# A change to a kernel

A Trainium2 kernel in raw Bass. Each change is traced through the code before it is run; then its result is given, and at the end why.

## The inputs

From the reference program:

~~~python
kernel_name = 'mk_hybrid_d1_jaxref_r8_a42d21'
~~~

The reference program's inputs, by name, type and shape:

~~~text
L0_attn_a_u: float32 [16, 256, 128]
L0_attn_a_W_in: float32 [548, 128]
L0_attn_a_conv_w: float32 [288, 1, 4]
L0_attn_a_conv_b: float32 [288]
L0_attn_a_dt_bias: float32 [4]
L0_attn_a_A_log: float32 [4]
L0_attn_a_D: float32 [4]
L0_attn_a_norm_w: float32 [256]
L0_attn_a_W_out: float32 [128, 256]
L0_attn_b_Win: float32 [512, 128]
L0_attn_b_A_log: float32 [256, 16]
L0_attn_b_WB: float32 [16, 128]
L0_attn_b_WC: float32 [16, 128]
L0_attn_b_Wdt: float32 [256, 128]
L0_attn_b_bdt: float32 [256]
L0_attn_b_dt_bias: float32 [256]
L0_attn_b_gamma: float32 [256]
L0_attn_b_beta: float32 [256]
L0_attn_b_Wout: float32 [128, 256]
L0_ffn_wqkv: float32 [2, 128, 1536]
L0_ffn_q_scale: float32 [2, 64]
L0_ffn_k_scale: float32 [2, 64]
L0_ffn_wo: float32 [2, 512, 128]
L0_ffn_ln_g: float32 [2, 128]
L0_ffn_ln_b: float32 [2, 128]
L0_ffn_w1: float32 [2, 128, 682]
L0_ffn_b1: float32 [2, 682]
L0_ffn_w2: float32 [2, 341, 128]
L0_ffn_b2: float32 [2, 128]
~~~

## The kernel

This version passes the check below. Parts that the changes do not touch are left out, as marked.

~~~python
import numpy as np
import concourse.bass as bass
from concourse import mybir
from contextlib import ExitStack
D, SEQ, BATCH = 128, 256, 16
NT = 2 * SEQ
PAIRS = BATCH // 2
NTOK = BATCH * SEQ
HEADS, DH, WINDOW, DEPTH = 8, 64, 64, 2
INNER = HEADS * DH
HID = 341
HID_TILES = [(0, 128), (128, 128), (256, HID - 256)]
DI = 256
NS = 16
# ... lines 15 to 35 left out
REST, N_REST = layout(
    [("rotary", 2 * 4 * DH)]
    + [(f"{name}{l}", n) for l in range(DEPTH) for name, n in LAYER]
    + [("b_win", 4 * 128), ("b_wbc", 32), ("b_wdt", 2 * 128), ("b_alog", 2 * NS), ("b_bdt", 2), ("b_dtb", 2),
       ("b_gamma", 2), ("b_beta", 2), ("b_wout", 2 * 128)])
BF, N_BF = layout([("ident16", 128), ("band", 256), ("causal", 384), ("sel", 32 * 128)])
def program(nc, x_in, first_in, rest_in, bf_in, out):
# ... lines 43 to 45 left out
    with ctx:
        def sb(name, shape, dt=f32):
            return ctx.enter_context(nc.sbuf_tensor(name, shape, dt))
        def sem(name):
            return ctx.enter_context(nc.semaphore(name))
# ... lines 51 to 66 left out
        def shared(phase, shape):
            at = used.get(phase, 0)
            n = int(np.prod(shape[1:]))
            used[phase] = at + n
            assert used[phase] <= ARENA
            a = arena[0:shape[0], at:at + n]
            if len(shape) == 3:
                a = a.rearrange("p (a b) -> p a b", a=shape[1])
            if len(shape) == 4:
                a = a.rearrange("p (a b c) -> p a b c", a=shape[1], b=shape[2])
            return a
        psum = ctx.enter_context(nc.psum_tensor("psum", [128, 8, 512], f32))
        bank = [psum[:, k, :] for k in range(8)]
        STAT = bank[7]
        XC = sb("XC", [128, NT])
        CEN = sb("CEN", [128, NT])
        LSQ = sb("LSQ", [128, NT])
        LLOG = LRS = LSQ
        LRS2 = sb("LRS2", [128, NT])
        CEN2 = sb("CEN2", [128, NT])
        LSQ2 = sb("LSQ2", [128, NT])
# ... lines 88 to 101 left out
        sg_bias = sb("sg_bias", [128, 2 * NS])
        th_bias = sb("th_bias", [128, 2 * NS])
        dt_bias_b = sb("dt_bias_b", [128, 2])
# ... lines 105 to 114 left out
        ZS = shared("ssd", [128, 2, NT])
        Y = shared("ssd", [128, 2, NT])
        YS = shared("ssd", [128, 2, NT])
        used["mamba"] = used["ssd"]
        ZA = [ZS, shared("ssd", [128, 2, NT])]
        XA = [shared("ssd", [128, 2, NT]) for _ in range(2)]
        BA = [shared("ssd", [NS, NT]) for _ in range(2)]
        CA = [shared("ssd", [NS, NT]) for _ in range(2)]
        sp = sb("sp", [128, 8, 16])
        adt = sb("adt", [128, 2, 16])
        SEG_BANK, Y_BANK, CB_BANK, X_BANK = (bank[0], bank[1]), (bank[2], bank[3]), bank[4], (bank[6], bank[5])
        convW = shared("ssd", [128, CONV, 304])
        XN = shared("ssd", [128, 2, SEQ + CONV - 1])
        AM = shared("ssd", [128, 2, 3, 128])
        LM = shared("ssd", [128, 2, 384])
        MM = shared("ssd", [128, 2, 384])
        XT = [shared("ssd", [128, 4, DI]) for _ in range(2)]
# ... lines 132 to 155 left out
        SLOTS = DEPTH * PAIRS
        R = shared("layers", [128, NTOK])
        QKT = [shared("layers", [128, 8, NT]) for _ in range(2)]
        VT = [shared("layers", [128, 6, INNER]) for _ in range(2)]
        OT = [shared("layers", [128, 4, NT]) for _ in range(2)]
        HA = sb("HA", [128, NT])
        HF = sb("HF", [128, NT])
        HN = sb("HN", [128, NT])
        SQN = shared("layers", [128, 2, INNER])
        CQ = shared("layers", [128, 2, INNER])
# ... lines 166 to 173 left out
        PT = shared("layers", [128, 2, 512])
        GE = shared("layers", [128, 3, NT])
        S_BANK, P_BANK, O_BANK = (bank[0], bank[1]), (bank[2], bank[3]), bank[4]
        QK_BANK, T_BANK = bank[5], bank[6]
        HID_BANK = ((T_BANK, STAT, T_BANK), (STAT, T_BANK, STAT))
# ... lines 179 to 217 left out
        DEEP = 4
        ZM = [ZS, shared("mamba", [128, 2, NT])]
        XI = shared("mamba", [128, 2, NT])
        AV = shared("mamba", [128, 2, NT])
        WV = shared("mamba", [128, 2, NT])
        LV = shared("mamba", [128, 2, NT])
        PV = shared("mamba", [128, 2, NT])
        U = [shared("mamba", [128, 2, NT]) for _ in range(2)]
        LD = [shared("mamba", [128, 2, NT]) for _ in range(2)]
        BR = shared("mamba", [96, NT])
        BS = [sb(f"BS{k}", [96, NT], bf16) for k in range(2)]
        RG = shared("mamba", [128, DEEP, NT])
# ... lines 230 to 249 stand in the diff
        m_in = sem("m_in")
        m_zp = sem("m_zp")
        m_zg = sem("m_zg")
        m_zs = sem("m_zs")
        m_vp = sem("m_vp")
        m_abs = sem("m_abs")
        m_exp = sem("m_exp")
        m_w = sem("m_w")
        m_lost = sem("m_lost")
        m_ln = sem("m_ln")
        m_max = sem("m_max")
# ... lines 261 to 268 left out
        m_bs = sem("m_bs")
        m_bd = sem("m_bd")
# ... lines 271 to 282 left out
        LN_M = PAIRS
        class Slot:
            def __init__(self, eng, ph, i, j, last=None):
                self.eng, self.ph, self.i, self.j = eng, ph, i, j
# ... lines 287 to 290 left out
                self.outer = last + 2 < PAIRS
# ... lines 292 to 296 left out
            def layer(self, m):
                assert (self.j + m) // PAIRS == (self.last + m) // PAIRS
                return (self.j + m) // PAIRS
            def tokens(self, m):
                at = (self.j + m) % PAIRS * NT
                return bass.ds(self.i * (2 * NT) + at, NT) if self.looped else slice(at, at + NT)
            def wait_ge(self, semaphore, per, n, slot=0):
                self.count(semaphore, 2 * per, per * (SLOTS * self.ph + self.j + slot) + n)
            def wait_pair(self, semaphore, slot):
                self.count(semaphore, 2, PAIRS * self.ph + (self.j + slot) % PAIRS + 1)
# ... lines 307 to 316 left out
        def passes(eng, ph, slot):
            for n in (-2, -1, 0, 1):
                slot(Slot(eng, ph, 0, n))
            with eng.Fori(0, 2) as i:
                for j in (2, 3):
                    slot(Slot(eng, ph, i, j, j + 2))
            for n in range(6, PAIRS + 1):
                slot(Slot(eng, ph, 0, n))
            with eng.Fori(0, PAIRS // 2 - 1) as i:
                for j in (PAIRS + 1, PAIRS + 2):
                    slot(Slot(eng, ph, i, j, j + PAIRS - 4))
            for n in (SLOTS - 1, SLOTS):
                slot(Slot(eng, ph, 0, n))
        class Turn:
            def __init__(self, eng, i, j):
                self.eng, self.i, self.j = eng, i, j
                self.looped = not isinstance(i, int)
                self.states = 0 <= j < PAIRS
                self.before = 1 <= j
                self.after = j < PAIRS - 1
            def wait_ge(self, semaphore, per, n, pair=0):
                const = per * (self.j + pair) + n
                if self.looped:
                    assert const > 0
                    self.eng.wait_ge(semaphore, self.i * (2 * per) + const)
                elif const > 0:
                    self.eng.wait_ge(semaphore, const)
            def tokens(self, m):
                at = (self.j + m) * NT
                return bass.ds(self.i * (2 * NT) + at, NT) if self.looped else slice(at, at + NT)
        def pairs(eng, turn):
            turn(Turn(eng, 0, -1))
            turn(Turn(eng, 0, 0))
            with eng.Fori(0, PAIRS // 2 - 1) as i:
                for j in (1, 2):
                    turn(Turn(eng, i, j))
            turn(Turn(eng, 0, PAIRS - 1))
            turn(Turn(eng, 0, PAIRS))
# ... lines 355 to 361 left out
        def _(sp_):
            sp_.dma_start(first[:, :], first_in).then_inc(in_first, 16)
            sp_.dma_start(X[:, :], x_in).then_inc(in_x, 16)
            sp_.dma_start(tabs16[:, :], bf_in).then_inc(in_first, 16)
            sp_.dma_start(rest[:, :], rest_in).then_inc(in_rest, 16)
            def mixed_values(k, b):
                v = VT[k.side(1)]
                k.wait_ge(f_v, 4, 2 * b + 2, slot=1)
                sp_.dma_start(v[0:64, 4 + b, :], v[0:64, 2 * b + 1, :]).then_inc(f_vm[b], 16)
                sp_.dma_start(v[64:128, 4 + b, :], v[64:128, 2 * b, :]).then_inc(f_vm[b], 16)
            def sp_slot(k):
                if k.pre:
                    mixed_values(k, 0)
                    mixed_values(k, 1)
# ... lines 376 to 383 stand in the diff
            pool.wait_ge(in_first, 32)
            def pool_heads(t):
                if not t.states:
                    return
                t.wait_ge(a_adt, 1, 1)
                for q in range(8):
                    b, h = divmod(q, SSD_HEADS)
                    t.wait_ge(a_seg, 8, q - 1)
                    a = adt[:, t.j % 2, :].rearrange("p (b t h) -> p b t h", b=2, t=2)[:, b, :, h:h + 1]
                    nc.gpsimd.tensor_tensor(AM[:, q % 2, 0:2, :], F("strict").rearrange("p (t s) -> p t s", t=2),
                                            a.to_broadcast([128, 2, 128]), ALU.mult)
                    nc.gpsimd.tensor_tensor(AM[:, q % 2, 2, :], F("ones"), a[:, 1, :].to_broadcast([128, 128]),
                                            ALU.mult).then_inc(a_am, 1)
            pairs(pool, pool_heads)
            def rotated(k, m, n):
                k.wait_ge(f_prod, 8, n + 1, slot=m)
                nc.gpsimd.tensor_tensor(CQ[:, n % 2, :], CQ[:, n % 2, :], SQN[:, n % 2, :], ALU.add).then_inc(f_rope, 1)
            def scaled(k, m, n):
# ... lines 402 to 404 left out
                nc.gpsimd.tensor_tensor(heads, heads, SC[:, n % 2, :].unsqueeze(2).to_broadcast([128, HEADS, DH]),
                                        ALU.mult).then_inc(f_qk, 1)
            def proportions(k, m, g):
# ... lines 408 to 410 left out
                nc.gpsimd.tensor_tensor(p, p, RS[:, s, :, :].rearrange("p r t -> p (r t)").unsqueeze(2).to_broadcast([128, 4, 128]),
                                        ALU.mult).then_inc(f_rp, 1)
            def pool_slot(k):
                for g in range(8):
                    if item(k, 4 * g, 2):
                        rotated(k, *item(k, 4 * g, 2))
                    if k.heads(g + 1):
                        proportions(k, *k.heads(g + 1))
                    if item(k, 4 * g, 2):
                        scaled(k, *item(k, 4 * g, 2))
            def layers_pool(ph):
                passes(pool, ph, pool_slot)
            pool.wait_ge(a_x, PAIRS)
# ... lines 424 to 433 stand in the diff
                        t.wait_ge(m_rg, STEPS, k + 1)
                        t.wait_ge(m_vb, STEPS, k + 1 - DEEP)
                        if k == 0:
                            t.wait_ge(m_u, 1, 1)
                        nc.gpsimd.tensor_tensor(WU[:, k % DEEP, :], RG[:, k % DEEP, :], U[t.j % 2][:, k % 2, :],
                                                ALU.mult).then_inc(m_wu, 1)
                        if k % 2 == 0 and k >= 4:
                            odd_times_c(t, k // 2 - 2)
                    if not t.after:
                        continue
                    if k == 16:
# ... lines 445 to 447 left out
                    if k == 18:
                        t.wait_ge(m_l1p, 1, 1, pair=1)
                        t.wait_ge(m_max, 2, 2, pair=1)
                        nc.gpsimd.tensor_tensor(LV[:, :, :], LV[:, :, :], PV[:, :, :], ALU.add).then_inc(m_dt, 1)
                    if k == 21:
                        t.wait_ge(m_dt, 1, 1, pair=1)
                        t.wait_ge(m_xi, 2, 2, pair=1)
                        t.wait_ge(m_wu, STEPS, STEPS, pair=-1)
                        nc.gpsimd.tensor_tensor(U[(t.j + 1) % 2][:, :, :], LV[:, :, :], XI[:, :, :], ALU.mult).then_inc(m_u, 1)
                if t.states:
                    odd_times_c(t, NS - 2)
                    odd_times_c(t, NS - 1)
            pairs(pool, pool_turn)
            pool.wait_ge(m_x, PAIRS)
            layers_pool(1)
        @block.tensor
        def _(pe):
# ... lines 465 to 499 left out
            def a_pe_beginning(t, h):
# ... lines 501 to 526 left out
                elif h == 12:
                    t.wait_ge(a_act, 6, 2, pair=1)
                    t.wait_ge(a_x, 1, 1, pair=-1)
                    for half, dst in enumerate((X_BANK[1], STAT)):
                        mm(dst, F("a_win", 128 * half, 128 * half + 128), XN[:, :, 3:3 + SEQ],
                           start=True, stop=True).then_inc(a_z, 1)
                elif h in (14, 15):
                    part = h - 14
                    t.wait_ge(a_act, 6, (4, 5)[part], pair=1)
                    for tt in (2 * part, 2 * part + 1):
                        for k in range(2):
                            at = 256 * (tt % 2) + 128 * k
                            last = nc.tensor.transpose(X_BANK[part][:, at:at + 128],
                                                       XA[(t.j + 1) % 2][:, k, 128 * tt:128 * tt + 128], F("ident"))
                    last.then_inc(a_xtp, 1)
            def a_pe_ending(t, h):
                if h in (3, 4):
                    half = h - 3
                    t.wait_ge(a_ysq, 2, half + 1, pair=-1)
                    if half == 0 and t.states:
                        t.wait_ge(a_act, 6, 6)
                    last = mm(STAT, F("mean256"), YS[:, half, :], start=half == 0, stop=half == 1)
                    if half:
                        last.then_inc(a_ms, 1)
                elif h in (8, 9):
# ... lines 552 to 554 left out
                    last = mm(STAT, F("a_wout", 128 * half, 128 * half + 128), Y[:, half, :], start=half == 0, stop=half == 1)
                    if half:
                        last.then_inc(a_out, 1)
            def a_pe_turn(t):
                for h in range(16):
                    if t.states and h % 2 == 0:
# ... lines 561 to 571 left out
                    if t.states and h % 2 and h >= 3:
                        head_out(t, (h - 3) // 2)
                if t.states:
# ... lines 575 to 577 left out
            pe.wait_ge(a_x, PAIRS)
            for l in range(DEPTH):
                for g in range(2):
                    for m, (at, size) in enumerate(HID_TILES):
                        mm(bank[0][0:size, 8 * l + 3 * g + m:8 * l + 3 * g + m + 1],
                           W(f"w1{l}", HID * g + at, HID * g + at + size), W(f"lb{l}"), start=True, stop=True)
            for k in range(2):
                last = mm(bank[0][:, 16:17], W("b_wout", 128 * k, 128 * k + 128), W("b_beta", k, k + 1),
# ... lines 586 to 630 left out
            def out_projection(k, half):
# ... lines 632 to 636 left out
                for j in (2 * half, 2 * half + 1):
                    last = mm(STAT, W(f"wo{l}", 128 * j, 128 * j + 128), OT[k.side(-1)][:, j, :], start=j == 0, stop=j == 3)
                if half:
                    last.then_inc(f_at, 1)
            def inner_mean(k):
                k.wait_ge(inner.ready, 1, 1, slot=-1)
                mm(STAT, F("mean128"), HF[:, :], start=True, stop=True).then_inc(inner.mean, 1)
            def inner_var(k):
                k.wait_ge(inner.sq, 1, 1, slot=-1)
                mm(STAT, F("mean128"), LSQ[:, :], start=True, stop=True).then_inc(inner.var, 1)
# ... lines 647 to 670 left out
            def down_projection(k, m):
                size = HID_TILES[m][1]
                k.wait_ge(f_ga, 3, max(m, 1) + 1, slot=-1)
                last = mm(STAT, W(f"w2{k.layer(-1)}", 128 * m, 128 * m + 128, p=size), GE[0:size, m, :],
# ... lines 675 to 677 left out
            def outer_mean(k):
# ... lines 679 to 682 left out
                mm(STAT, F("mean128"), XC[:, :], start=True, stop=True).then_inc(outer.mean, 1)
            def outer_var(k):
                k.wait_pair(outer.sq, 2)
                mm(STAT, F("mean128"), LSQ2[:, :], start=True, stop=True).then_inc(outer.var, 1)
            def project(k, m, n):
                tt, part = divmod(n, 2)
# ... lines 689 to 691 left out
                mm(QK_BANK, HA[:, 128 * tt:128 * tt + 128],
                   W(f"wqkv{k.layer(m)}", INNER * part, INNER * part + INNER), start=True, stop=True).then_inc(f_pj, 1)
# ... lines 694 to 704 left out
            def to_features(k, m, n):
                part = n % 2
# ... lines 707 to 722 left out
                for c in range(4):
                    last = nc.tensor.transpose(T_BANK[:, 128 * c:128 * c + 128],
                                               CQ[:, part, 128 * c:128 * c + 128], F("ident"))
# ... lines 726 to 762 left out
                    if k.heads(g):
                        flip(k, *k.heads(g))
                    for h in range(4 * g, 4 * g + 4):
                        pe_dense(k, h)
            def layers_pe(ph):
                passes(pe, ph, pe_slot)
            layers_pe(0)
            def spread(t, s, column, dst, done):
                mm(dst, T16("sel", 128 * column, 128 * column + 128, p=96), BS[t.j % 2][:, :],
                   start=True, stop=True).then_inc(done, 1)
            def spread_b(t, k):
                t.wait_ge(m_hs, STEPS, k - 1)
# ... lines 775 to 783 stand in the diff
                    last.then_inc(done, 1)
            def pe_ending(t, k):
                if k in (1, 2):
                    t.wait_ge(m_g, 2, k, pair=-1)
                    half_sum(k - 1, lambda half: F("mean256"), Y, m_mean)
                elif k in (5, 6):
                    t.wait_ge(m_sq, 2, k - 4, pair=-1)
                    t.wait_ge(m_cen, 2, 2, pair=-1)
                    half_sum(k - 5, lambda half: F("mean256"), YS, m_var)
                elif k in (13, 14):
                    t.wait_ge(m_n, 2, k - 12, pair=-1)
                    if t.after and k == 13:
                        t.wait_ge(m_abs, 2, 2, pair=1)
                        t.wait_ge(m_max, 2, 2, pair=1)
                    half_sum(k - 13, lambda half: W("b_wout", 128 * half, 128 * half + 128), Y, m_out)
            def pe_beginning(t, k):
                if k == 1:
                    t.wait_ge(m_in, 1, 1, pair=1)
                    t.wait_ge(m_zs, 2, 2)
                    mm(SIDE, F("mean128"), XC[:, :], start=True, stop=True).then_inc(ln_mean, 1)
                elif k == 4:
                    pe_wait_ln(t, ln_sq)
                    mm(SIDE, F("mean128"), LSQ[:, :], start=True, stop=True).then_inc(ln_var, 1)
                elif k in (9, 10):
# ... lines 808 to 812 left out
                    mm((SIDE, STAT)[half], W("b_wdt", 128 * half, 128 * half + 128), HN[:, :],
                       start=True, stop=True).then_inc(m_vp, 1)
                elif k in (13, 15):
                    half = (k - 13) // 2
                    if half:
                        t.wait_ge(m_xi, 2, 1, pair=1)
                    else:
                        t.wait_ge(m_abs, 2, 1, pair=1)
                        t.wait_ge(m_max, 2, 1, pair=1)
                    mm(SIDE, W("b_win", 128 * half, 128 * half + 128), HN[:, :], start=True, stop=True).then_inc(m_xp, 1)
                elif k == 17:
                    t.wait_ge(m_xi, 2, 2, pair=1)
                    mm(SIDE[0:32, :], W("b_wbc"), HN[:, :], start=True, stop=True).then_inc(m_bp, 1)
# ... lines 826 to 831 stand in the diff
                if k < 2:
                    t.wait_ge(m_g, 2, k + 1, pair=-1)
                mm(ACC_BANK[k % 2], F("ident"), PC[:, k % DEEP, :], start=k < 2, stop=k >= STEPS - 2).then_inc(m_acc, 1)
            def pe_wait_ln(t, semaphore):
                t.wait_ge(semaphore, 1, LN_M + 1, pair=1)
# ... lines 837 to 851 stand in the diff
                        pe_beginning(t, k)
                    if t.states and k >= 2:
                        accumulate(t, k - 2)
                if t.states:
                    accumulate(t, STEPS - 2)
                    accumulate(t, STEPS - 1)
            pairs(pe, pe_turn)
            layers_pe(1)
        @block.scalar
        def _(act):
            A = nc.scalar.activation
            EXP_LN = "natural_log_exp_and_others"
# ... lines 864 to 867 left out
            def a_act_ending(t, h):
# ... lines 869 to 872 left out
                elif h == 6:
                    t.wait_ge(a_ms, 1, 1, pair=-1)
                    A(LRS2[:, :], STAT, ACT.Ln, bias=eps_col[:, :]).then_inc(a_log, 1)
                    t.wait_ge(a_log, 1, 1, pair=-1)
                    A(LRS2[:, :], LRS2[:, :], ACT.Exp, scale=-0.5).then_inc(a_rs, 1)
            def a_act_beginning(t, h):
# ... lines 879 to 882 left out
                elif h == 4:
                    t.wait_ge(ln_var, 1, 1, pair=1)
                    A(LLOG[:, :], X_BANK[1], ACT.Ln, bias=eps_col[:, :]).then_inc(ln_log, 1)
# ... lines 886 to 892 left out
                elif h == 10:
                    t.wait_ge(a_spd, 2, 2, pair=1)
                    A(sp[:, 4, :], sp[:, 3, :], ACT.Ln).then_inc(a_sp, 1)
                    for k in range(2):
                        t.wait_ge(a_z, 5, k + 1, pair=1)
                        A(XA[side][:, k, :], X_BANK[k], ACT.Silu, bias=F("a_convb", k, k + 1)).then_inc(a_act, 1)
                    nc.scalar.preload_act_table_set(EXP_LN)
                elif h == 13:
                    for k, dst in enumerate((BA, CA)):
                        t.wait_ge(a_z, 5, 3, pair=1)
                        rows = slice(32 * k, 32 * k + NS)
                        A(dst[side][:, :], X_BANK[0][rows, :], ACT.Silu, bias=F("a_convb_bc")[rows, :]).then_inc(a_act, 1)
                    for k in range(2):
                        t.wait_ge(a_z, 5, k + 4, pair=1)
                        A(ZA[side][:, k, :], (X_BANK[1], STAT)[k], ACT.Silu).then_inc(a_act, 1)
                    nc.scalar.preload_act_table_set(EXP_LN)
            def a_act_turn(t):
                for h in range(16):
                    if t.states and h % 2 == 0:
# ... lines 912 to 922 left out
            def exponentials(k, m, g, r):
                p, s = P[:, 2 * (g % 2) + r, :], g % 2
                k.wait_ge(f_nb, 16, 2 * g + r + 1, slot=m)
                A(p[:, 0:128], p[:, 0:128], ACT.Exp, bias=NB[:, s, r, 0:1], scale=-1.0, accum_out=LS[:, s, r, 0:1])
                A(p[:, 128:256], p[:, 128:256], ACT.Exp, bias=NB[:, s, r, 1:2], scale=-1.0,
                  accum_out=LS[:, s, r, 1:2]).then_inc(f_exp, 1)
            def flipped(k, m, g):
                k.wait_ge(f_pv, 8, g - 1, slot=m)
                k.wait_ge(f_ptp, 8, g + 1, slot=m)
                A(PT[:, g % 2, :], P_BANK[g % 2], ACT.Copy).then_inc(f_pta, 1)
# ... lines 933 to 935 left out
            def inverse_root(norm, wait, variance, root):
                wait(norm.var)
                A(root, variance, ACT.Ln, bias=eps_col[:, :]).then_inc(norm.log, 1)
                wait(norm.log)
                A(root, root, ACT.Exp, scale=-0.5).then_inc(norm.rs, 1)
            def gelus(k):
                for m, (at, size) in enumerate(HID_TILES):
                    k.wait_ge(f_g, 3, m + 1, slot=-1)
                    A(GE[0:size, m, :], HID_BANK[1][m][0:size, :], ACT.Gelu,
                      bias=b1f[0:size, k.layer(-1), 3 + m:4 + m]).then_inc(f_ge, 1)
# ... lines 946 to 950 left out
            def values(k, tt):
                k.wait_ge(f_vp, 4, tt + 1, slot=1)
                A(VT[k.side(1)][:, tt, :], T_BANK, ACT.Copy).then_inc(f_v, 1)
            def norms(k, m, n):
                k.wait_ge(f_ss, 8, n + 1, slot=m)
                A(SL[:, n % 2, :], SS[:, n % 2, :], ACT.Ln, bias=floor_col[:, :], scale=SS_SCALE).then_inc(f_sl, 1)
                k.wait_ge(f_sl, 8, n + 1, slot=m)
                A(SR[:, n % 2, :], SL[:, n % 2, :], ACT.Exp, bias=unscale_col[:, :], scale=-0.5).then_inc(f_sr, 1)
            def features(k, m, n):
                tt, part = divmod(n, 2)
                k.wait_ge(f_xp, 8, n + 1, slot=m)
                A(QKT[k.side(m)][:, 4 * part:4 * part + 4, 128 * tt:128 * tt + 128],
                  T_BANK.rearrange("p (c t) -> p c t", t=128), ACT.Copy).then_inc(f_qkt, 1)
            def act_dense(k, h):
# ... lines 965 to 970 left out
                if k.outer and h == 5:
                    inverse_root(outer, outer_at, STAT, LSQ2[:, :])
                if k.post and h == 12:
                    square_centred(inner, inner_at, CEN[:, :], LSQ[:, :])
                if k.post and h == 14:
                    inverse_root(inner, inner_at, STAT, LSQ[:, :])
# ... lines 977 to 997 left out
            def layers_act(ph):
                nc.scalar.preload_act_table_set(EXP_LN)
                passes(act, ph, act_slot)
            layers_act(0)
            SIG_TANH = "sigmoid_and_others"
            def act_ending(t, k):
# ... lines 1004 to 1007 left out
                elif k == 10:
                    t.wait_ge(m_var, 1, 1, pair=-1)
                    A(LRS2[:, :], STAT, ACT.Ln, bias=eps_col[:, :]).then_inc(m_log, 1)
                    t.wait_ge(m_log, 1, 1, pair=-1)
                    A(LRS2[:, :], LRS2[:, :], ACT.Exp, scale=-0.5).then_inc(m_rs, 1)
            def act_beginning(t, k):
                if k == 5:
                    t.wait_ge(ln_cen, 1, LN_M + 1, pair=1)
                    A(LSQ[:, :], CEN[:, :], ACT.Square).then_inc(ln_sq, 1)
                elif k == 10:
                    t.wait_ge(ln_var, 1, LN_M + 1, pair=1)
                    A(LLOG[:, :], SIDE, ACT.Ln, bias=eps_col[:, :]).then_inc(ln_log, 1)
                    t.wait_ge(ln_log, 1, LN_M + 1, pair=1)
                    A(LRS[:, :], LLOG[:, :], ACT.Exp, scale=-0.5).then_inc(ln_rs, 1)
                elif k == 14:
                    nc.scalar.preload_act_table_set(EXP_LN)
                    t.wait_ge(m_dc, 1, 1)
                    t.wait_ge(m_u, 1, 1)
# ... lines 1026 to 1031 stand in the diff
                    A(LV[:, :, :], WV[:, :, :], ACT.Ln).then_inc(m_ln, 1)
                    nc.scalar.preload_act_table_set(SIG_TANH)
                elif k in (17, 19):
                    half = (k - 17) // 2
                    t.wait_ge(m_xp, 2, half + 1, pair=1)
                    A(XI[:, half, :], SIDE, ACT.Copy).then_inc(m_xi, 1)
# ... lines 1038 to 1045 stand in the diff
                    A(BS[(t.j + 1) % 2][32 * part:32 * part + 32, :], BR[32 * part:32 * part + 32, :],
                      ACT.Copy).then_inc(m_bs, 1)
                if k in (24, 27):
                    half = (k - 24) // 3
                    t.wait_ge(m_zp, 2, half + 1, pair=1)
                    A(ZM[(t.j + 1) % 2][:, half, :], SIDE, ACT.Sigmoid).then_inc(m_zg, 1)
                if k == 24:
                    nc.scalar.preload_act_table_set(EXP_LN)
# ... lines 1054 to 1063 stand in the diff
                        c = NS * (k % 2) + k // 2
                        d = LD[t.j % 2][:, k % 2, :]
                        if k == 0:
                            t.wait_ge(m_ld, 1, 1)
                        t.wait_ge(m_wu, STEPS, k + 1 - DEEP)
                        A(RG[:, k % DEEP, :], d, ACT.Sigmoid, bias=sg_bias[:, c:c + 1], scale=-1.0).then_inc(m_rg, 1)
                        t.wait_ge(m_hs, STEPS, k + 1 - DEEP)
# ... lines 1071 to 1078 stand in the diff
                        act_ending(t, k)
                    if t.after:
# ... lines 1081 to 1088 stand in the diff
        @block.vector
        def _(dve):
            v = nc.vector
            TT, TS, STT = v.tensor_tensor, v.tensor_scalar, v.scalar_tensor_tensor
            v.memset(eps_col[:, :], EPS)
            v.memset(floor_col[:, :], SS_FLOOR)
            v.memset(unscale_col[:, :], LN_UNSCALE)
            v.memset(XN[:, :, 0:CONV - 1], 0.0)
            v.memset(HA[:, :], 0.0)
            v.memset(HF[:, :], 0.0)
            v.memset(P[:, :, :], 0.0)
            dve.wait_ge(in_first, 32)
            dve.wait_ge(pre_aexp, 1)
            for c in range(CONV):
                TT(convW[:, c, 0:272], F("a_win", 256, 528), F("a_convw", 288 * c, 288 * c + 272), ALU.mult)
                TT(convW[:, c, 288:304], F("a_win", 528, 544), F("a_convw", 288 * c + 272, 288 * c + 288), ALU.mult)
                v.memset(convW[:, c, 272:288], 0.0)
            for k in range(2):
                last = TS(F("a_wout", 128 * k, 128 * k + 128), F("a_wout", 128 * k, 128 * k + 128),
                          F("a_normw", k, k + 1), None, ALU.mult)
# ... lines 1109 to 1111 left out
            def a_dve_ending(t, h):
                if h == 0:
                    t.wait_ge(a_y, 8, 8, pair=-1)
                    for k in range(2):
                        STT(Y[:, k, :], XA[(t.j - 1) % 2][:, k, :], F("a_d", k, k + 1), Y_BANK[k], ALU.mult, ALU.add).then_inc(a_yd, 1)
                elif h == 1:
                    for k in range(2):
                        t.wait_ge(a_yd, 2, k + 1, pair=-1)
                        TT(Y[:, k, :], Y[:, k, :], ZA[(t.j - 1) % 2][:, k, :], ALU.mult).then_inc(a_yg, 1)
                elif h == 7:
                    t.wait_ge(a_rs, 1, 1, pair=-1)
                    for k in range(2):
                        t.wait_ge(a_yg, 2, k + 1, pair=-1)
                        TT(Y[:, k, :], Y[:, k, :], LRS2[:, :], ALU.mult).then_inc(a_yn, 1)
                elif h == 10:
                    xs = X[:, t.tokens(-1)]
                    t.wait_ge(a_out, 1, 1, pair=-1)
                    TT(xs, xs, STAT, ALU.add).then_inc(a_x, 1)
            def a_dve_beginning(t, h):
                side = (t.j + 1) % 2
                if h == 0:
                    t.wait_ge(ln_cen, 1, 1)
                    TS(XC[:, :], X[:, t.tokens(1)], 1.0, None, ALU.mult).then_inc(ln_in, 1)
                elif h == 1:
                    t.wait_ge(ln_mean, 1, 1, pair=1)
                    t.wait_ge(ln_in, 1, 1, pair=1)
                    TT(CEN[:, :], XC[:, :], X_BANK[1], ALU.subtract).then_inc(ln_cen, 1)
                elif h == 5:
# ... lines 1140 to 1142 left out
                    TT(XN[:, :, CONV - 1:], pair(CEN), pair(LRS), ALU.mult).then_inc(ln_out, 1)
                elif h == 7:
                    t.wait_ge(a_dt, 1, 1, pair=1)
                    TT(sp[:, 0, :], X_BANK[1][:, 0:16], F("a_dtb"), ALU.add).then_inc(a_spd, 1)
                elif h == 9:
                    t.wait_ge(a_sp, 3, 2, pair=1)
                    TS(sp[:, 3, :], sp[:, 2, :], 1.0, None, ALU.add).then_inc(a_spd, 1)
                elif h == 11:
                    t.wait_ge(a_spd, 2, 2, pair=1)
                    STT(sp[:, 5, :], sp[:, 3, :], -1.0, sp[:, 2, :], ALU.add, ALU.subtract).then_inc(a_adt1, 1)
                    t.wait_ge(a_adt1, 3, 1, pair=1)
                    t.wait_ge(a_sp, 3, 3, pair=1)
                    TT(sp[:, 6, :], sp[:, 4, :], sp[:, 5, :], ALU.subtract).then_inc(a_adt1, 1)
                    t.wait_ge(a_adt1, 3, 2, pair=1)
                    STT(sp[:, 7, :], sp[:, 0, :], 0.0, sp[:, 6, :], ALU.max, ALU.add).then_inc(a_adt1, 1)
                    t.wait_ge(a_adt1, 3, 3, pair=1)
                    STT(adt[:, side, :], sp[:, 7, :], -1.0, a_exp[:, :], ALU.mult, ALU.mult).then_inc(a_adt, 1)
                elif h == 15:
                    for tt in range(4):
                        t.wait_ge(a_xtp, 2, tt // 2 + 1, pair=1)
                        at = 256 * (tt % 2)
                        TT(XT[side][:, tt, :].rearrange("p (h d) -> p h d", h=SSD_HEADS),
                           X_BANK[tt // 2][:, at:at + 256].rearrange("p (h d) -> p h d", h=SSD_HEADS),
                           sp[:, 7, 4 * tt:4 * tt + 4].unsqueeze(2).to_broadcast([128, SSD_HEADS, DH]), ALU.mult).then_inc(a_xt, 1)
            def a_dve_turn(t):
                for h in range(16):
                    if t.states and h % 2 == 0:
# ... lines 1170 to 1173 left out
                        TT(MM[:, q % 2, :], LM[:, q % 2, :], CB_BANK[:, 0:384], ALU.mult).then_inc(a_mm, 1)
# ... lines 1175 to 1179 left out
            dve.wait_ge(a_x, PAIRS)
            dve.wait_ge(in_rest, 16)
            dve.wait_ge(pre_ps, 1)
            for l in range(DEPTH):
                for g in range(2):
                    for m, (at, size) in enumerate(HID_TILES):
                        c = 3 * g + m
                        TT(b1f[0:size, l, c:c + 1], bank[0][0:size, 8 * l + c:8 * l + c + 1],
                           W(f"b1{l}", c, c + 1, p=size), ALU.add)
                TS(W(f"w1{l}"), W(f"w1{l}"), W(f"lg{l}"), None, ALU.mult)
                for t in range(2):
                    TT(tab[:, l, t, :, :].rearrange("p a d -> p (a d)"), W("rotary", 4 * DH * t, 4 * DH * t + 4 * DH),
                       W(f"qks{l}"), ALU.mult)
            v.tensor_copy(out_bias_b[:, :], bank[0][:, 16:17])
            for k in range(2):
                TS(W("b_wout", 128 * k, 128 * k + 128), W("b_wout", 128 * k, 128 * k + 128), W("b_gamma", k, k + 1),
                   None, ALU.mult)
            TT(dt_bias_b[:, :], W("b_bdt"), W("b_dtb"), ALU.add)
            TS(sg_bias[:, :], W("b_alog"), -1.0, float(np.log(2.0)), ALU.mult, ALU.add)
            TS(th_bias[:, :], W("b_alog"), -0.5, float(0.5 * np.log(2.0)), ALU.mult, ALU.add).then_inc(pre_b, 1)
            dve.wait_ge(pre_b, 1)
            dve.wait_ge(a_x, PAIRS)
            def shifted(src, dst, done):
                TS(dst[0:64, :], src[0:64, :], 1.0, None, ALU.mult)
                TS(dst[64:128, :].rearrange("p (b t) -> p b t", b=2)[:, :, 1:],
                   src[64:128, :].rearrange("p (b t) -> p b t", b=2)[:, :, 0:SEQ - 1], 1.0, None, ALU.mult).then_inc(done, 1)
            def maxima(k, m, g, r):
                p, s = P[:, 2 * (g % 2) + r, :], g % 2
                v.tensor_tensor_reduce(p[:, 0:128], S_BANK[r][:, 0:128], T16("band", 0, 128), -1.0, 3e38,
                                       ALU.add, ALU.min, NB[:, s, r, 0:1])
                v.tensor_tensor_reduce(p[:, 128:256], S_BANK[r][:, 128:256], T16("band", 128, 256), -1.0, 3e38,
                                       ALU.add, ALU.min, NB[:, s, r, 1:2]).then_inc(f_nb, 1)
# ... lines 1212 to 1226 left out
            def after_attention(k):
                r = R[:, k.tokens(-1)]
                k.wait_ge(f_at, 1, 1, slot=-1)
                TT(r, r, STAT, ALU.add).then_inc(f_r1, 1)
                k.wait_ge(f_r1, 1, 1, slot=-1)
                shifted(r, HF, inner.ready)
            def centre(norm, wait, src, mean, dst):
                wait(norm.mean)
                TT(dst, src, mean, ALU.subtract).then_inc(norm.cen, 1)
            def normalise(norm, wait, centred, root, dst):
                wait(norm.rs)
                wait(norm.cen)
                TT(dst, centred, root, ALU.mult).then_inc(norm.out, 1)
            def gated(k, m):
                size = HID_TILES[m][1]
                k.wait_ge(f_a, 3, m + 1, slot=-1)
                STT(GE[0:size, m, :], HID_BANK[0][m][0:size, :], b1f[0:size, k.layer(-1), m:m + 1],
                    GE[0:size, m, :], ALU.add, ALU.mult).then_inc(f_ga, 1)
            def after_feed_forward(k):
                r = R[:, k.tokens(-1)]
                k.wait_ge(f_ff, 1, 1, slot=-1)
                STT(r, STAT, W(f"b2{k.layer(-1)}"), r, ALU.add, ALU.add).then_inc(f_r2, 1)
                if k.layer(-1) == DEPTH - 1:
                    k.wait_ge(f_r2, 1, 1, slot=-1)
                    xs = X[:, k.tokens(-1)]
                    TT(xs, xs, r, ALU.add).then_inc(f_x, 1)
            def begin_slot(k):
                if k.layer(1):
                    k.wait_ge(f_r2, 1, 1, slot=1 - PAIRS)
# ... lines 1256 to 1260 left out
            def products(k, m, n):
                tt, part = divmod(n, 2)
# ... lines 1263 to 1267 left out
                TT(CQ[:, part, :].rearrange("p (h d) -> p h d", h=HEADS), QK_BANK.rearrange("p (h d) -> p h d", h=HEADS),
                   t[:, part, :].unsqueeze(1).to_broadcast([128, HEADS, DH]), ALU.mult)
                y = SQN[:, part, :].rearrange("p (h r d) -> p h r d", h=HEADS, r=2)
                for r in range(2):
                    sin = t[:, 2 + part, 32 * r:32 * r + 32].unsqueeze(1).to_broadcast([128, HEADS, 32])
                    last = TT(y[:, :, r, :], x[:, :, 1 - r, :], sin, ALU.mult)
# ... lines 1274 to 1278 left out
            def clipped(k, m, n):
                k.wait_ge(f_sr, 8, n + 1, slot=m)
                k.wait_ge(f_qk, 8, n - 1, slot=m)
                TS(SC[:, n % 2, :], SR[:, n % 2, :], NORM_CLIP, None, ALU.min).then_inc(f_sc, 1)
            def dve_dense(k, h):
# ... lines 1284 to 1289 left out
                if k.outer and h == 0:
                    if k.j > -2:
                        k.wait_pair(outer.cen, 1)
                    TS(XC[:, :], X[:, k.tokens(2)], 1.0, None, ALU.mult).then_inc(outer.ready, 1)
                if k.outer and h == 2:
                    k.wait_pair(outer.ready, 2)
                    centre(outer, outer_at, XC[:, :], STAT, CEN2[:, :])
                if k.outer and h == 7:
                    normalise(outer, outer_at, CEN2[:, :], LSQ2[:, :], R[:, k.tokens(2)])
                if k.post:
                    if h == 7:
                        after_attention(k)
                    elif h == 11:
                        centre(inner, inner_at, HF[:, :], STAT, CEN[:, :])
# ... lines 1304 to 1333 left out
            def layers_dve(ph):
                passes(dve, ph, dve_slot)
            layers_dve(0)
            dve.wait_ge(f_x, PAIRS)
            v.memset(AB[:, :, :].rearrange("p k (b t) -> p (k b) t", b=2)[:, :, 0:1], 0.0).then_inc(m_az, 1)
            dve.wait_ge(m_az, 1)
            def times_b(t, k):
                t.wait_ge(m_bb, STEPS, k + 1)
                t.wait_ge(m_wu, STEPS, k + 1)
                TT(B_BANK[k % 2], WU[:, k % DEEP, :], B_BANK[k % 2], ALU.mult).then_inc(m_vb, 1)
            def states(t, k):
                t.wait_ge(m_vb, STEPS, k + 1)
                t.wait_ge(m_ab, STEPS, k + 1)
# ... lines 1347 to 1356 stand in the diff
                    t.wait_ge(m_zs, 2, k + 1, pair=-1)
                    TT(Y[:, k, :], ZM[(t.j - 1) % 2][:, k, :], ACC_BANK[k], ALU.mult).then_inc(m_g, 1)
                elif k in (3, 4):
                    half = k - 3
                    t.wait_ge(m_mean, 1, 1, pair=-1)
                    t.wait_ge(m_g, 2, half + 1, pair=-1)
                    TT(Y[:, half, :], Y[:, half, :], STAT, ALU.subtract).then_inc(m_cen, 1)
                elif k in (9, 10):
                    half = k - 9
                    t.wait_ge(m_rs, 1, 1, pair=-1)
                    t.wait_ge(m_cen, 2, half + 1, pair=-1)
                    TT(Y[:, half, :], Y[:, half, :], LRS2[:, :], ALU.mult).then_inc(m_n, 1)
                elif k == 16:
                    xs = X[:, t.tokens(-1)]
                    t.wait_ge(m_out, 1, 1, pair=-1)
                    STT(xs, STAT, out_bias_b[:, :], xs, ALU.add, ALU.add).then_inc(m_x, 1)
            def dve_beginning(t, k):
                if k == 0:
                    t.wait_ge(ln_cen, 1, LN_M + 1)
                    TS(XC[:, :], X[:, t.tokens(1)], 1.0, None, ALU.mult).then_inc(m_in, 1)
                elif k == 2:
                    t.wait_ge(ln_mean, 1, LN_M + 1, pair=1)
                    t.wait_ge(m_in, 1, 1, pair=1)
                    TT(CEN[:, :], XC[:, :], SIDE, ALU.subtract).then_inc(ln_cen, 1)
                elif k == 8:
                    t.wait_ge(ln_rs, 1, LN_M + 1, pair=1)
                    t.wait_ge(ln_cen, 1, LN_M + 1, pair=1)
                    t.wait_ge(m_bp, 1, 1)
                    t.wait_ge(m_zp, 2, 2)
                    TT(HN[:, :], CEN[:, :], LRS[:, :], ALU.mult).then_inc(ln_out, 1)
                elif k == 11:
# ... lines 1388 to 1396 stand in the diff
                elif k in (19, 21):
                    part = (k - 19) // 2
                    bs = BS[(t.j + 1) % 2]
# ... lines 1400 to 1406 stand in the diff
                    t.wait_ge(m_ln, 1, 1, pair=1)
                    TS(WV[:, :, :], LV[:, :, :], 1e-19, None, ALU.max).then_inc(m_dc, 1)
                elif k in (23, 26):
                    half = (k - 23) // 3
                    z = ZM[(t.j + 1) % 2][:, half, :]
                    t.wait_ge(m_zg, 2, half + 1, pair=1)
                    TT(z, z, SIDE, ALU.mult).then_inc(m_zs, 1)
            def dve_turn(t):
                if t.states:
                    times_b(t, 0)
                for k in range(STEPS):
                    if t.states:
                        states(t, k)
                        if k + 1 < STEPS:
# ... lines 1421 to 1428 left out
            dve.wait_ge(m_x, PAIRS)
            layers_dve(1)
def shape_tables():
# ... lines 1432 to 1435 left out
    half = np.arange(0, DH, 2, dtype=np.float32)
# ... lines 1437 to 1457 left out
    for s in range(32):
        for part in range(3):
            sel[32 * part + s, s, :] = 1.0
# ... lines 1461 to 1469 left out
def kernel(**inputs):
# ... lines 1471 to 1476 left out
    A = {k[10:]: a for k, a in g.items() if k.startswith("L0_attn_a_")}
# ... lines 1478 to 1481 left out
    f.update({
        "a_win": A["W_in"].T, "a_convw": np.tile(A["conv_w"][:, 0, :].T.reshape(1, -1), (128, 1)),
        "a_convb": cols(A["conv_b"][:256, None], 2), "a_convb_bc": np.pad(A["conv_b"][256:].reshape(2, NS), ((0, 0), (0, 32 - NS))).reshape(64, 1),
# ... lines 1485 to 1505 left out
    args = [nc.dram_tensor(f"in_{k}", a.shape, mybir.dt.from_np(a.dtype), kind="ExternalInput").ap()
            for k, a in arrays.items()]
    out = nc.dram_tensor("out", (D, NTOK), mybir.dt.float32, kind="ExternalOutput").ap()
# ... lines 1509 to 1511 left out
~~~

## The check

Each version is built for the chip and then run in the instruction-level simulator with its race detector on. The run must end, and the outputs must be finite and agree with the reference within bounds. A version can fail by a data race, a semaphore race, a deadlock, NaN or inf, wrong values, a read of memory that it has not written, or a refusal by the build. The simulator fills memory that was never written with NaN and refuses most reads of bytes that still belong to an earlier tile.

## Change 1, to the kernel above

~~~diff
--- before.py
+++ after.py
@@ -230,20 +230,23 @@
         AB = shared("mamba", [128, DEEP, NT])
         WU = shared("mamba", [128, DEEP, NT])
         HS = shared("mamba", [128, DEEP, NT])
-        CS = shared("mamba", [128, 2, NT])
+        CS = shared("mamba", [128, 4, NT])
+        CF = [shared("mamba", [32, NT]) for k in range(2)]
         PC = shared("mamba", [128, DEEP, NT])
-        B_BANK, C_BANK, ACC_BANK = (bank[0], bank[2]), (bank[1], bank[3]), (bank[4], bank[5])
+        B_BANK, ACC_BANK = (bank[0], bank[2]), (bank[4], bank[5])
         SIDE = bank[6]
         STEPS = 2 * NS
         m_bb = sem("m_bb")
-        m_bc = sem("m_bc")
+        m_cf = sem("m_cf")
+        m_cr = sem("m_cr")
+        c_rows = nc.dram_tensor("c_rows", (2, NS, NT), f32).ap()
         m_rg = sem("m_rg")
         m_ab = sem("m_ab")
         m_az = sem("m_az")
         m_wu = sem("m_wu")
         m_vb = sem("m_vb")
         m_hs = sem("m_hs")
-        m_cs = sem("m_cs")
+        m_cs = [sem(f"m_cs{k}") for k in range(4)]
         m_pce = sem("m_pce")
         m_pco = sem("m_pco")
         m_acc = sem("m_acc")
@@ -376,8 +379,17 @@
                 if k.ph and k.post and k.layer(-1) == DEPTH - 1:
                     k.wait_pair(f_x, -1)
                     sp_.dma_start(out[:, k.tokens(-1)], X[:, k.tokens(-1)]).then_inc(out_done, 16)
-            for ph in range(2):
-                passes(sp_, ph, sp_slot)
+            passes(sp_, 0, sp_slot)
+            for j in range(PAIRS):
+                for s in range(NS):
+                    if s == 0:
+                        sp_.wait_ge(m_cf, j + 1)
+                        sp_.dma_start(c_rows[j % 2, :, :], CF[j % 2][NS:2 * NS, :]).then_inc(m_cr, 16)
+                        sp_.wait_ge(m_cr, 16 * j + 16)
+                    if NS * j + s >= 4:
+                        sp_.wait_ge(m_pco, NS * j + s - 3)
+                    sp_.dma_start(CS[:, s % 4, :], c_rows[j % 2, s:s + 1, :].to_broadcast([128, NT])).then_inc(m_cs[s % 4], 16)
+            passes(sp_, 1, sp_slot)
             sp_.wait_ge(out_done, 16 * PAIRS)
         @block.gpsimd
         def _(pool):
@@ -424,10 +436,10 @@
             layers_pool(0)
             def odd_times_c(t, s):
                 k = 2 * s + 1
-                t.wait_ge(m_cs, NS, s + 1)
+                t.wait_ge(m_cs[s % 4], 64, 16 * (s // 4) + 16)
                 t.wait_ge(m_hs, STEPS, k + 1)
                 t.wait_ge(m_acc, STEPS, k + 1 - DEEP)
-                nc.gpsimd.tensor_tensor(PC[:, k % DEEP, :], HS[:, k % DEEP, :], CS[:, s % 2, :], ALU.mult).then_inc(m_pco, 1)
+                nc.gpsimd.tensor_tensor(PC[:, k % DEEP, :], HS[:, k % DEEP, :], CS[:, s % 4, :], ALU.mult).then_inc(m_pco, 1)
             def pool_turn(t):
                 for k in range(STEPS):
                     if t.states:
@@ -775,9 +787,6 @@
                 if k == 0:
                     t.wait_ge(m_bs, 3, 3)
                 spread(t, k, k // 2, B_BANK[k % 2], m_bb)
-            def spread_c(t, s):
-                t.wait_ge(m_pce, NS, s - 1)
-                spread(t, s, NS + s, C_BANK[s % 2], m_bc)
             def half_sum(k, weight, source, done):
                 last = mm(STAT, weight(k), source[:, k, :], start=k == 0, stop=k == 1)
                 if k:
@@ -826,6 +835,7 @@
                 elif k in (20, 23):
                     half = (k - 20) // 3
                     t.wait_ge(m_zs if half else m_bd, 2, 1, pair=1)
+                    t.wait_ge(m_cf, 1, 1, pair=1)
                     mm(SIDE, W("b_win", 256 + 128 * half, 384 + 128 * half), HN[:, :], start=True, stop=True).then_inc(m_zp, 1)
             def accumulate(t, k):
                 t.wait_ge(m_pco if k % 2 else m_pce, NS, k // 2 + 1)
@@ -837,15 +847,11 @@
             def pe_turn(t):
                 if t.states:
                     spread_b(t, 0)
-                    spread_c(t, 0)
                     spread_b(t, 1)
-                    spread_c(t, 1)
                 for k in range(STEPS):
                     if t.states:
                         if k + 2 < STEPS:
                             spread_b(t, k + 2)
-                        if k % 2 == 0 and 2 <= k < STEPS - 2:
-                            spread_c(t, k // 2 + 1)
                     if t.before:
                         pe_ending(t, k)
                     if t.after:
@@ -1026,6 +1032,7 @@
                     for half in range(2):
                         t.wait_ge(m_vp, 2, half + 1, pair=1)
                         A(AV[:, half, :], (SIDE, STAT)[half], ACT.Abs, bias=dt_bias_b[:, half:half + 1]).then_inc(m_abs, 1)
+                        A(PV[:, half, :], (SIDE, STAT)[half], ACT.Relu, bias=dt_bias_b[:, half:half + 1]).then_inc(m_max, 1)
                     t.wait_ge(m_abs, 2, 2, pair=1)
                     A(AV[:, :, :], AV[:, :, :], ACT.Exp, scale=-1.0).then_inc(m_exp, 1)
                     t.wait_ge(m_w, 1, 1, pair=1)
@@ -1038,8 +1045,10 @@
                 elif k == 21:
                     t.wait_ge(m_bp, 1, 1, pair=1)
                     t.wait_ge(m_bb, STEPS, STEPS, pair=-1)
-                    t.wait_ge(m_bc, NS, NS, pair=-1)
-                    A(BS[(t.j + 1) % 2][0:32, :], SIDE[0:32, :], ACT.Copy).then_inc(m_bs, 1)
+                    t.wait_ge(m_pco, NS, NS, pair=-1)
+                    A(CF[(t.j + 1) % 2][:, :], SIDE[0:32, :], ACT.Copy).then_inc(m_cf, 1)
+                    t.wait_ge(m_cf, 1, 1, pair=1)
+                    A(BS[(t.j + 1) % 2][0:32, :], CF[(t.j + 1) % 2][:, :], ACT.Copy).then_inc(m_bs, 1)
                 elif k in (23, 25):
                     part = (k - 21) // 2
                     t.wait_ge(m_bd, 2, part, pair=1)
@@ -1054,10 +1063,6 @@
                     t.wait_ge(m_dc, 1, 1, pair=1)
                     A(LD[(t.j + 1) % 2][:, :, :], WV[:, :, :], ACT.Ln).then_inc(m_ld, 1)
                     nc.scalar.preload_act_table_set(SIG_TANH)
-            def copy_c(t, s):
-                t.wait_ge(m_bc, NS, s + 1)
-                t.wait_ge(m_pco, NS, s - 1)
-                A(CS[:, s % 2, :], C_BANK[s % 2], ACT.Copy).then_inc(m_cs, 1)
             def act_turn(t):
                 for k in range(STEPS):
                     if t.states:
@@ -1071,8 +1076,6 @@
                         A(AB[:, k % DEEP, :].rearrange("p (b t) -> p b t", b=2)[:, :, 1:],
                           d.rearrange("p (b t) -> p b t", b=2)[:, :, 1:], ACT.Tanh, bias=th_bias[:, c:c + 1],
                           scale=-0.5).then_inc(m_ab, 1)
-                        if k % 2 == 0 and k:
-                            copy_c(t, k // 2 - 1)
                     if k == 10:
                         nc.scalar.preload_act_table_set(EXP_LN)
                     if t.before:
@@ -1081,8 +1084,6 @@
                         act_beginning(t, k)
                     if k == 10:
                         nc.scalar.preload_act_table_set(SIG_TANH)
-                if t.states:
-                    copy_c(t, NS - 1)
             pairs(act, act_turn)
             nc.scalar.preload_act_table_set(EXP_LN)
             layers_act(1)
@@ -1347,10 +1348,10 @@
                 t.wait_ge(m_pco if k % 2 else m_pce, NS, k // 2 - 1)
                 v.tensor_tensor_scan(HS[:, k % DEEP, :], AB[:, k % DEEP, :], B_BANK[k % 2], 0.0, ALU.mult, ALU.add).then_inc(m_hs, 1)
             def times_c(t, k):
-                t.wait_ge(m_cs, NS, k // 2 + 1)
+                t.wait_ge(m_cs[k // 2 % 4], 64, 16 * (k // 8) + 16)
                 t.wait_ge(m_hs, STEPS, k + 1)
                 t.wait_ge(m_acc, STEPS, k + 1 - DEEP)
-                TT(PC[:, k % DEEP, :], HS[:, k % DEEP, :], C_BANK[k // 2 % 2], ALU.mult).then_inc(m_pce, 1)
+                TT(PC[:, k % DEEP, :], HS[:, k % DEEP, :], CS[:, k // 2 % 4, :], ALU.mult).then_inc(m_pce, 1)
             def dve_ending(t, k):
                 if k in (0, 1):
                     t.wait_ge(m_acc, STEPS, STEPS - 1 + k, pair=-1)
@@ -1388,9 +1389,6 @@
                     t.wait_ge(m_exp, 1, 1, pair=1)
                     t.wait_ge(m_ld, 1, 1)
                     TS(WV[:, :, :], AV[:, :, :], 1.0, None, ALU.add).then_inc(m_w, 1)
-                    for half in range(2):
-                        TS(PV[:, half, :], (SIDE, STAT)[half], dt_bias_b[:, half:half + 1], 0.0,
-                           ALU.add, ALU.max).then_inc(m_max, 1)
                 elif k == 13:
                     t.wait_ge(m_w, 1, 1, pair=1)
                     STT(AV[:, :, :], WV[:, :, :], -1.0, AV[:, :, :], ALU.add, ALU.subtract).then_inc(m_lost, 1)
@@ -1400,7 +1398,7 @@
                     t.wait_ge(m_bs, 3, part + 1, pair=1)
                     if part:
                         t.wait_ge(m_bd, 2, 1, pair=1)
-                    TT(BR[32 * part + 32:32 * part + 64, :], BR[32:64, :] if part else SIDE[0:32, :],
+                    TT(BR[32 * part + 32:32 * part + 64, :], BR[32:64, :] if part else CF[(t.j + 1) % 2][:, :],
                        bs[32 * part:32 * part + 32, :], ALU.subtract).then_inc(m_bd, 1)
                 elif k == 20:
                     t.wait_ge(m_dt, 1, 1, pair=1)
~~~

### Trace

1. The hunks, in order.
 - Allocation: `CS` grows from 2 to 4 slots. `CF` is two `[32, NT]` fp32 tiles. `C_BANK` (banks 1 and 3) goes. `m_bc` goes, `m_cf` and `m_cr` come, `m_cs` becomes four semaphores. `c_rows` is a DRAM tensor (2, 16, 512).
 - SP: between the two `passes`, a loop over 8 pairs and 16 states moves `CF` to `c_rows`, then broadcasts rows to `CS[:, s % 4, :]`.
 - Pool: `odd_times_c` waits on `m_cs[s % 4]` and reads slot `s % 4`.
 - PE: `spread_c` goes; the `m_zp` matmul also waits on `m_cf`.
 - ACT: Relu writes `PV` and increments `m_max`; k == 21 fills `CF`, then `BS`; `copy_c` goes.
 - DVE: `times_c` reads `CS`; the `PV` writes go; the BR subtraction reads `CF`.

2. Space. `shared` asserts `used[phase] <= ARENA`, and ARENA is not printed. Counting floats per partition:
 - Mamba starts at 3072 for ZS, Y and YS. ZM adds 1024, XI/AV/WV/LV/PV 5120, U and LD 4096, BR 512, RG/AB/WU/HS 8192, the old CS 1024, PC 2048. The total is 25088.
 - The change adds 1024 for CS and 1024 for CF, giving 27136 floats, or 108544 bytes.
 - Layers holds R 4096, QKT 8192, VT 6144, OT 4096, SQN, CQ and PT 1024 each, GE 1536. That is 27136 at least.

 The layers phase already passed its assert at no less than the new mamba total, so the printed sums fit. Lines 105 to 114 could add to the ssd start; they are left out.

3. Values of C. Row 16+s of `SIDE[0:32, :]` was C row s (`NS + s` in `spread_c`). `CF[j % 2][NS:2 * NS, :]` takes rows 16 to 31, and `c_rows[j % 2, s:s + 1, :]` is C row s. ACT in turn j writes `CF[(j + 1) % 2]`, so turn -1 writes CF[0] for pair 0 and SP reads CF[0] at j = 0. The path is now fp32 throughout, instead of three bf16 parts summed. The indices agree.

4. SP counts. At j = 0, s = 0 it waits `m_cf` ≥ 1, copies, waits `m_cr` ≥ 16, and loads slot 0. The write to DRAM and the read of it are two DMAs; the Trainium skill's DMA page says only the full completion count orders such a pair, and that count is waited for. At s = 4 it waits `m_pco` ≥ 1, which is Pool's s = 0. At j = 3, s = 0 it waits ≥ 45, the item 44 (pair 2, s = 12), the last user of slot 0. At j = 7, s = 15 it waits ≥ 124, item 123. Each count names exactly the Pool reader of the reused slot.

5. Consumer counts. Slot q gets four loads per pair, which add 64 to its semaphore per pair. Pair 0, s = 0 waits 16; s = 5 waits 32 on `m_cs[1]`; pair 7, s = 15 waits 448+48+16 = 512 on `m_cs[3]`. For DVE, k = 30 gives s = 15, `30 // 2 % 4` = 3 and `16 * 3 + 16` = 64. Can two loads share a semaphore in flight? The next load of a slot waits for a Pool product that itself waited for the previous full count, so no.

6. Does SP order itself after DVE's read of the slot? SP waits on `m_pco` only, while `times_c` signals `m_pce`. Pool's item s waits `m_hs` ≥ 2s+2, so DVE's `states(t, 2s+1)` is complete. If `times_c(t, 2s)` precedes that scan in DVE's strict FIFO, the read is covered. The `m_acc` wait alone only covers the even product of s-2. The call site lies in left-out lines 1421 to 1428. What is printed is that `times_c` takes the step number k, waits for `m_hs` ≥ k+1, and has no visible tail call after the step loop. A call in the same even step closes this; a call one step later, after `states(2s+1)`, would leave a race. The printed lines do not settle it and show no such race.

7. Reuse of `CF` and `c_rows`. In turn j, ACT overwrites the CF of pair j-1 after `m_pco` ≥ 16j, so every Pool product of pair j-1 is done. Those waited on CS loads, which SP issued after `m_cr` of that pair: the DMA read is over. DVE's CF read for pair j-1 gave `m_bd`, which ACT's k == 23 copy in the previous turn already waited for. `c_rows[j % 2]` is rewritten after `m_cf` ≥ j+1, produced in turn j-1 after `m_pco` ≥ 16(j-1), which covers all loads of pair j-2. Ordered.

8. Phase borders. SP's first CS write follows `m_cf` 1, which follows `m_bp`, made from `HN`, which DVE writes only after `f_x` ≥ PAIRS. Layer-phase users of those arena bytes feed that result. At the end, DVE and Pool wait `m_x` ≥ PAIRS, behind every accumulation and so behind every CS read. SP's second `passes` follows its own loads.

9. `PV` and `m_max`. Relu(x + bias) equals the old add-then-max. ACT sits at k == 14 under the printed `t.wait_ge(m_u, 1, 1)`; Pool makes U after its `m_dt` add of that pair, and waits on `m_dt`, so the earlier `PV` read has ended. PE's overwrites of SIDE and STAT wait `m_max` 1 and 2, which now count ACT's reads. Relu needs no other table: the Trainium skill's ScalarE page lists relu as filler in every set.

10. SIDE at k == 20. DVE no longer reads SIDE there; ACT does, once, and the matmul waits `m_cf` at pair+1. The following BS copy reads CF after the `m_cf` wait. DVE's subtraction waits `m_bs` 1, which follows. Its inputs CF and `bs[0:32]` both start at partition 0, so the two SBUF inputs share a quadrant; for part 1, both start at 32.

11. Deadlock. ACT in turn j needs `m_pco` of pair j-1, which needs loads released by `m_cf` j, made in turn j-2. DVE's step 2s needs load s, which needs Pool's s-4, performed at Pool step 2s-4 and needing only `m_hs` 2s-6 and `m_acc` 2s-10. No ring closes. Negative or zero counts skip outside loops; in loops j = 1 gives `m_pco` const 16, above the assert.

12. Removed blocks. No printed wait on `m_bc` or the old `m_cs` remains. BS reuse now needs only `m_bb`, since `spread_c` was its other PE reader. Pool and DVE both take HS and CS from SBUF, which is legal for each.

13. Weighing. No fault is certain in the printed lines. The riskiest new access is the CS reload against DVE's even product: `t.wait_ge(m_hs, STEPS, k + 1)` in `odd_times_c` closes it if the unseen call comes before the odd scan. A data race there is the main alternative; an unseen ARENA or semaphore limit is the minor one. The forecast is a pass.

Verdict before the run: it passes the check (chance of passing: 77 in 100).

### Result

The version passed the check. It also gave the right result on a Trainium2 chip.

## Why change 1 passed

A near version failed with a data race:

~~~text
PsumBankConflict: PSUM bank conflict (core 0): DVE READ(psum) and the earlier Activation READ(psum) both use PSUM bank 6, partitions 0-31, and nothing orders them: the earlier instruction is Activation instruction #1542 and engine DVE is only synchronized with Activation instructions through #1541.
Prior Instruction I-13333 : ACT Activation out=[dt.float32@arena_set+24064:[[27136, 32], [1, 512]]] in=[dt.float32@psum_set+3072:[[4096, 32], [1, 512]], 0, 1, 0] func=ActivationFunctionType.Copy  update:S[m_cf]++1
[cut]
~~~

From that version to this one:

~~~diff
--- before.py
+++ after.py
@@ -1046,7 +1046,8 @@
                     t.wait_ge(m_bp, 1, 1, pair=1)
                     t.wait_ge(m_bb, STEPS, STEPS, pair=-1)
-                    A(BS[(t.j + 1) % 2][0:32, :], SIDE[0:32, :], ACT.Copy).then_inc(m_bs, 1)
                     t.wait_ge(m_pco, NS, NS, pair=-1)
                     A(CF[(t.j + 1) % 2][:, :], SIDE[0:32, :], ACT.Copy).then_inc(m_cf, 1)
+                    t.wait_ge(m_cf, 1, 1, pair=1)
+                    A(BS[(t.j + 1) % 2][0:32, :], CF[(t.j + 1) % 2][:, :], ACT.Copy).then_inc(m_bs, 1)
                 elif k in (23, 25):
                     part = (k - 21) // 2
@@ -1398,5 +1399,5 @@
                     if part:
                         t.wait_ge(m_bd, 2, 1, pair=1)
-                    TT(BR[32 * part + 32:32 * part + 64, :], BR[32:64, :] if part else SIDE[0:32, :],
+                    TT(BR[32 * part + 32:32 * part + 64, :], BR[32:64, :] if part else CF[(t.j + 1) % 2][:, :],
                        bs[32 * part:32 * part + 32, :], ALU.subtract).then_inc(m_bd, 1)
                 elif k == 20:
~~~

The easiest place to break is `SIDE`, bank 6, where B and C rows arrive. This version reads it there from ACT only, once: `A(CF[(t.j + 1) % 2][:, :], SIDE[0:32, :], ACT.Copy).then_inc(m_cf, 1)`. ACT then waits for `m_cf`, makes `BS` from `CF` and increments `m_bs`. DVE waits for `m_bs` and subtracts from `CF` in SBUF, so it reads no PSUM there.

In the near version ACT read `SIDE` twice: the `BS` copy raising `m_bs`, then the `CF` copy raising `m_cf`. DVE waited only for `m_bs`. The message names the second copy, #1542 (`update:S[m_cf]++1`, input at 3072 = 6 × 512), and says DVE is ordered only through #1541, likely the `BS` copy. The DVE reader is not printed; likely it is the `SIDE` subtraction. In the kernel before the change, ACT's one read raised `m_bs`, so the same DVE wait covered it.

The deciding rule is in the message and the Trainium skill's PSUM page: accesses of two engines to one bank and quadrant, two reads included, need an order. `t.wait_ge(m_cf, 1, 1, pair=1)` before the `m_zp` matmul keeps PE off bank 6 until the copy ends.

The trace in hindsight. The forecast was right. Step 10 decided it: ACT reads `SIDE` once and DVE's wait follows.

- Step 7, "in the previous turn": for turn j, the `m_bd` wait on pair j-1 was in turn j-2.
- Step 11, "needing only": `odd_times_c` also waits for its `m_cs` load, and Pool's queue at step 2s-4 first waits `m_rg` 2s-3 and `m_vb` 2s-7 of that turn. No ring follows.
- Step 12, "needs only `m_bb`": DVE also reads `BS`, covered by `m_bd`.

Step 6 rested on left-out lines; the pass settles it for the simulator only. Step 2's space doubt is settled: the message's row step is 27136, equal to the sum, and `CF[0]` sits at 24064, the sum of the printed tiles before it.

To carry over. When a change adds a second read of a PSUM bank on one engine, check whether another engine's wait covers the last of those reads or only the first; reads against reads in one bank and quadrant collide too.
